# A change to a kernel

A Trainium2 kernel in Tile for eight cores. Each change is traced through the code before it is run; then its result is given, and at the end why.

## The inputs

From the reference program:

~~~python
kernel_name = 'mk_adj_preln_d4_adj_r2_cc2d4e'
~~~

The reference program's inputs, by name, type and shape, before any split over the cores:

~~~text
x: bfloat16 [8, 1024, 128]
adj: bfloat16 [8, 1024, 1024]
L0_gnn_eps: bfloat16 [1]
L0_gnn_W1: bfloat16 [128, 256]
L0_gnn_b1: bfloat16 [256]
L0_gnn_W2: bfloat16 [256, 128]
L0_gnn_b2: bfloat16 [128]
L1_gnn_W: bfloat16 [128, 128]
L1_gnn_b: bfloat16 [128]
L2_gnn_W_q: bfloat16 [128, 128]
L2_gnn_W_k: bfloat16 [128, 128]
L2_gnn_W_v: bfloat16 [128, 128]
L2_gnn_W_e: bfloat16 [8, 1]
L2_gnn_W_o: bfloat16 [128, 128]
L3_gnn_W: bfloat16 [4, 128, 128]
L3_gnn_w1: bfloat16 [4, 128]
L3_gnn_b1: bfloat16 [4]
L3_gnn_w2: bfloat16 [4, 128]
L3_gnn_b2: bfloat16 [4]
L3_gnn_alpha: bfloat16 [4]
L3_gnn_bias: bfloat16 [4, 128]
~~~

## The kernel

This version passes the check below.

~~~python
import concourse.bass as bass
import concourse.tile as tile
from concourse import mybir
from concourse.masks import make_identity
from concourse.kernels.custom_comms.mesh import tile_mesh_allgather_device
F32 = mybir.dt.float32
BF = mybir.dt.bfloat16
ALU = mybir.AluOpType
ACT = mybir.ActivationFunctionType
AX = mybir.AxisListType
P = 128
NT = 8
N = 1024
D = 128
HW = 512
def input_shard_spec():
    core = ("core_a", "core_b", "hbm")
    return {"x": (core, None, None), "adj": (core, None, None)}
def kernel(tc, ins, outs):
    nc = tc.nc
    out = outs[0]
    from contextlib import ExitStack
    with ExitStack() as st:
        cp = st.enter_context(tc.tile_pool(name="const", bufs=1))
        wk = st.enter_context(tc.tile_pool(name="work", bufs=2))
        sm = st.enter_context(tc.tile_pool(name="small", bufs=4))
        ps = st.enter_context(tc.tile_pool(name="psum", bufs=1, space=bass.MemoryType.PSUM))
        ET_ = mybir.EngineType
        body(ExitStack, gather, tc, nc, ins, out, cp, wk, sm, ps, lambda: tc.manual_schedule(engines={ET_.PE, ET_.Activation, ET_.DVE}))
def body(ExitStack, send, tc, nc, ins, out, cp, wk, sm, ps, manual):
    V, S, G, T = nc.vector, nc.scalar, nc.gpsimd, nc.tensor
    def big(dt=F32, shape=None):
        return ps.tile(shape or [P, 1024], dt, name="S", tag="S", bufs=3)
    def small(dt=F32, shape=None, tag=None):
        return ps.tile(shape or [P, 512], dt, name="A", tag="A", bufs=2)
    idb = cp.tile([P, P], BF, name="idb")
    make_identity(nc, idb[:])
    ones = cp.tile([P, P], BF, name="ones")
    G.memset(ones[:], 1.0)
    epsc = cp.tile([P, 1], F32, name="epsc")
    V.memset(epsc[:], 1e-5)
    wrm = cp.tile([P, HW], BF, name="wrm")
    V.memset(wrm[:], 0.001)
    S.preload_act_table_set("natural_log_exp_and_others")
    xb = cp.tile([P, NT, D], BF, name="xb", tag="xb")
    xin = ins["x"][0].rearrange("(a p b) d -> p a b d", a=2, p=P, b=4)
    adj = ins["adj"][0].rearrange("(a p b) m -> a b p m", a=2, p=P, b=4)
    adjN = cp.tile([P, NT, N], BF, name="adjN", tag="adjN")
    W1 = cp.tile([P, 256], BF, name="W1")
    W2 = cp.tile([P, 2, D], BF, name="W2")
    L1W = cp.tile([P, D], BF, name="L1W")
    Wqkvo = cp.tile([P, 4, D], BF, name="Wqkvo")
    W3 = cp.tile([P, 4, D], BF, name="W3")
    sv = cp.tile([P, 23], BF, name="sv")
    b2 = cp.tile([P, D], BF, name="b2")
    l1b = cp.tile([P, D], BF, name="l1b")
    biasb = cp.tile([P, 512], BF, name="biasb")
    w12 = cp.tile([P, 2, 4], BF, name="w12")
    def ld(o, i):
        nc.sync.dma_start(out=o, in_=i)
    def lda(t):
        ld(adjN[:, t, :], adj[t // 4, t % 4])
    ld(xb[:].rearrange("p (a b) d -> p a b d", a=2), xin)
    lda(0)
    ld(sv[:, 0:1], ins["L0_gnn_eps"][:].partition_broadcast(P))
    lda(1)
    ld(sv[:, 1:3], ins["L0_gnn_b1"].rearrange("(k p) -> p k", p=P))
    lda(2)
    ld(b2[:], ins["L0_gnn_b2"][:].partition_broadcast(P))
    lda(3)
    ld(W1[:], ins["L0_gnn_W1"][:, :])
    lda(4)
    ld(W2[:], ins["L0_gnn_W2"].rearrange("(k p) d -> p k d", p=P))
    lda(5)
    lda(6)
    lda(7)
    ld(L1W[:], ins["L1_gnn_W"][:, :])
    for i, nm in enumerate(("q", "k", "v", "o")):
        ld(Wqkvo[:, i, :], ins["L2_gnn_W_" + nm][:, :])
    ld(l1b[:], ins["L1_gnn_b"][:].partition_broadcast(P))
    ld(sv[:, 3:11], ins["L2_gnn_W_e"].rearrange("h o -> (h o)").partition_broadcast(P))
    ld(sv[:, 11:15], ins["L3_gnn_alpha"][:].partition_broadcast(P))
    b12 = cp.tile([P, 8], BF, name="b12")
    G.memset(b12[:], 0.0)
    ld(b12[0:1, 0:4], ins["L3_gnn_b1"].rearrange("(o h) -> o h", o=1))
    ld(b12[1:2, 0:4], ins["L3_gnn_b2"].rearrange("(o h) -> o h", o=1))
    ld(W3[:], ins["L3_gnn_W"].rearrange("h f o -> f h o"))
    ld(w12[:, 0, :], ins["L3_gnn_w1"].rearrange("h o -> o h"))
    ld(w12[:, 1, :], ins["L3_gnn_w2"].rearrange("h o -> o h"))
    ld(biasb[:], ins["L3_gnn_bias"].rearrange("h o -> (h o)").partition_broadcast(P))
    xs = cp.tile([P, NT, D], F32, name="xs")
    def ln_bn1(src, t0, nt):
        bss = []
        for t in range(t0, t0 + nt):
            bs = sm.tile([P, 6], F32, name="bs", bufs=9)
            V.bn_stats(out=bs[:], in_=src[:, t, :])
            bss.append(bs)
        return bss
    def ln_ag(bss):
        mv = sm.tile([P, NT, 2], F32, name="mv")
        for k in range(len(bss)):
            V.bn_aggr(out=mv[:, k, :], in_=bss[k][:])
        return mv
    def ln_bn(src, t0, nt):
        return ln_ag(ln_bn1(src, t0, nt))
    def ln_rs(mv, nt):
        lnv = sm.tile([P, NT], F32, name="lnv")
        S.activation(lnv[:, :nt], mv[:, :nt, 1], ACT.Ln, bias=epsc[:])
        rs = sm.tile([P, NT], F32, name="rs")
        S.activation(rs[:, :nt], lnv[:, :nt], ACT.Exp, scale=-0.5)
        return rs
    def ln_nm(mv, rs, t0, nt, extra=None):
        if extra is not None:
            V.tensor_tensor(rs[:, :nt], rs[:, :nt], extra[:, t0:t0 + nt], op=ALU.mult)
        nm = sm.tile([P, NT], F32, name="nm")
        V.scalar_tensor_tensor(nm[:, :nt], mv[:, :nt, 0], -1.0, rs[:, :nt], op0=ALU.mult, op1=ALU.mult)
        return nm
    def ln_apply(dst, src, t0, nt, rs, nm, nact=2):
        ys = []
        for k in range(nt):
            t = t0 + k
            if k < nact:
                S.activation(dst[:, t, 0:D], src[:, t, :], ACT.Relu, bias=nm[:, k:k + 1], scale=rs[:, k:k + 1])
            else:
                y = sm.tile([P, D], F32, name="lny")
                V.tensor_scalar(y[:], src[:, t, :], rs[:, k:k + 1], nm[:, k:k + 1], op0=ALU.mult, op1=ALU.add)
                ys.append((t, y))
        for t, y in ys:
            V.tensor_scalar(dst[:, t, 0:D], y[:], 0.0, None, op0=ALU.max)
    h0 = cp.tile([P, NT, D], BF, name="h0", tag="hA")
    adjT = cp.tile([P, NT, N], BF, name="adjT")
    svf = cp.tile([P, 23], F32, name="svf")
    eps1, we, al = svf[:, 0:1], svf[:, 3:11], svf[:, 11:15]
    b1 = svf[:, 1:3]
    epsI = cp.tile([P, P], BF, name="epsI")
    weI = cp.tile([P, 8, P], BF, name="weI")
    wT = cp.tile([P, 5, D], BF, name="wT")
    o1 = cp.tile([P, 2, N], BF, name="o1", tag="zp")
    h1 = cp.tile([P, NT, D], BF, name="h1")
    h0T = cp.tile([P, N], BF, name="h0T", tag="h0T")
    deg = cp.tile([P, NT], F32, name="deg")
    dpos = cp.tile([P, NT], F32, name="dpos")
    dinv = cp.tile([P, NT], F32, name="dinv")
    amax = cp.tile([P, NT], BF, name="amax")
    G.tensor_copy(out=svf[:, 0:3], in_=sv[:, 0:3])
    G.tensor_tensor(xs[:], xb[:], b2[:].unsqueeze(1).to_broadcast([P, NT, D]), op=ALU.add)
    def colblk(a, t, b):
        return a[:, t, :].rearrange("p (a q b) -> p a b q", a=2, q=P, b=4)[:, b // 4, b % 4, :]
    def Tst(t):
        pt = small(BF, [P, NT, P])
        for b in range(NT):
            T.transpose(pt[:, b, :], colblk(adjN, t, b), idb[:])
        return pt
    def Tev(t, pt):
        if t % 2 == 0:
            S.copy(out=adjT[:, :, t * P:(t + 1) * P], in_=pt[:])
        else:
            V.tensor_copy(out=adjT[:, :, t * P:(t + 1) * P], in_=pt[:])
    pag = big()
    pdb = big(F32, [P, 2, 512])
    pcc = big(F32, [P, NT, D])
    def Ast(c):
        c0 = c * 256
        pa = pag[:, c0:c0 + 256]
        for m in range(NT):
            T.matmul(pa, lhsT=h0[:, m, :], rhs=adjT[:, m, c0:c0 + 256], start=(m == 0), stop=(m == NT - 1))
            if m < 2:
                T.matmul(pag[:, c0 + m * P:c0 + (m + 1) * P], lhsT=h0[:, 2 * c + m, :], rhs=epsI[:], start=False, stop=False, skip_group_check=True)
    def Aev(c):
        c0 = c * 256
        S.copy(out=h0T[:, c0:c0 + 256], in_=pag[:, c0:c0 + 256])
    def Dmm(c):
        for t in (2 * c, 2 * c + 1):
            for m in range(NT):
                T.matmul(pdb[:, 0, t:t + 1], lhsT=adjT[:, m, t * P:(t + 1) * P], rhs=ones[:, 0:1], start=(m == 0), stop=(m == NT - 1))
    def Dst():
        V.tensor_scalar(deg[:], pdb[:, 0, 0:NT], 1.0, None, op0=ALU.add)
        V.tensor_scalar(dpos[:], deg[:], 0.0, None, op0=ALU.is_gt)
        V.tensor_scalar(dinv[:], deg[:], 1e-18, None, op0=ALU.max)
        S.activation(dinv[:], dinv[:], ACT.Ln)
        S.activation(dinv[:], dinv[:], ACT.Exp, scale=-0.5)
    def Dfin():
        V.tensor_tensor(dinv[:], dinv[:], dpos[:], op=ALU.mult)
    def Bst(c):
        c0 = c * 256
        pa = pdb[:, 1, :].rearrange("p (k n) -> p k n", k=2)
        for k in range(2):
            T.matmul(pa[:, k, :], lhsT=W1[:, k * P:(k + 1) * P], rhs=h0T[:, c0:c0 + 256], start=True, stop=True)
        S.activation(o1[:, 0, c0:c0 + 256], pa[:, 0, :], ACT.Relu, bias=b1[:, 0:1])
        V.tensor_scalar(o1[:, 1, c0:c0 + 256], pa[:, 1, :], b1[:, 1:2], 0.0, op0=ALU.add, op1=ALU.max)
    def Cst(c):
        cs = slice(2 * c, 2 * c + 2)
        for t in (2 * c, 2 * c + 1):
            for k in range(2):
                T.matmul(pcc[:, t, :], lhsT=o1[:, k, t * P:(t + 1) * P], rhs=W2[:, k, :], start=(k == 0), stop=(k == 1))
        V.tensor_tensor(xs[:, cs, :], xs[:, cs, :], pcc[:, cs, :], op=ALU.add)
    def Mx(t):
        m1 = wk.tile([P, 512], BF, name="m1")
        V.tensor_tensor(m1[:], adjN[:, t, 0:512], adjN[:, t, 512:1024], op=ALU.max)
        m2 = wk.tile([P, 256], BF, name="m2")
        V.tensor_tensor(m2[:], m1[:, 0:256], m1[:, 256:512], op=ALU.max)
        V.reduce_max(amax[:, t:t + 1], m2[:], axis=AX.X)
    qkw = cp.tile([P, 2, 2, 4, 32], BF, name="qkw")
    G.memset(qkw[:], 0.0)
    wTr = wT[:].rearrange("p w (g h d) -> p w g h d", g=2, h=4)
    a1T = cp.tile([P, N], BF, name="a1T", tag="aggT")
    h2 = cp.tile([P, NT, D], BF, name="h2", tag="hA")
    h2T = cp.tile([P, N], BF, name="h2T")
    qk = cp.tile([P, 2, 2, N], BF, name="qk", tag="qk")
    vx = cp.tile([P, NT, 8, 17], BF, name="vx")
    maskT = cp.tile([P, NT, N], BF, name="maskT")
    def mask(j):
        V.tensor_scalar(maskT[:, j, :], adjT[:, j, :], 0.0, None, op0=ALU.not_equal)
    def warm(n, ps_):
        for _ in range(n):
            T.matmul(ps_, lhsT=wrm[:, 0:P], rhs=wrm[:], start=True, stop=True)
    def early():
        warm(8, pdb[:, 1, :])
        p0 = Tst(0)
        p1 = Tst(1)
        m0 = ln_bn(xb, 0, 4)
        s0 = ln_rs(m0, 4)
        m1 = ln_bn(xb, 4, 4)
        n0 = ln_nm(m0, s0, 0, 4)
        ln_apply(h0, xb, 0, 4, s0, n0)
        s1 = ln_rs(m1, 4)
        warm(2, pdb[:, 1, :])
        Tev(0, p0)
        n1 = ln_nm(m1, s1, 4, 4)
        Tev(1, p1)
        ln_apply(h0, xb, 4, 4, s1, n1)
        p2 = Tst(2)
        p3 = Tst(3)
        V.scalar_tensor_tensor(epsI[:], idb[:], eps1, idb[:], op0=ALU.mult, op1=ALU.add)
        Tev(2, p2)
        Tev(3, p3)
        Ast(0)
        p4 = Tst(4)
        Aev(0)
        p5 = Tst(5)
        Tev(4, p4)
        Tev(5, p5)
        Bst(0)
        Ast(1)
        p6 = Tst(6)
        Aev(1)
        Cst(0)
        p7 = Tst(7)
        Tev(6, p6)
        Tev(7, p7)
        Bst(1)
        bA = ln_bn1(xs, 0, 2)
        Ast(2)
        Aev(2)
        Cst(1)
        Dmm(0)
        Bst(2)
        bA += ln_bn1(xs, 2, 2)
        Ast(3)
        Aev(3)
        Dmm(1)
        Cst(2)
        Bst(3)
        Dmm(2)
        Dmm(3)
        bB = ln_bn1(xs, 4, 2)
        Dst()
        mA = ln_ag(bA)
        sA = ln_rs(mA, 4)
        Dfin()
        Cst(3)
        nA = ln_nm(mA, sA, 0, 4, dinv)
        pw = small(BF, [P, NT, P])
        T.transpose(pw[:, 4, :], L1W[:], idb[:])
        for i in range(4):
            T.transpose(pw[:, i, :], Wqkvo[:, i, :], idb[:])
        warm(5, pdb[:, 1, :])
        ln_apply(h1, xs, 0, 4, sA, nA, 3)
        bB += ln_bn1(xs, 6, 2)
        mB = ln_ag(bB)
        sB = ln_rs(mB, 4)
        S.copy(out=wT[:], in_=pw[:, 0:5, :])
        pa1 = big()
        def agg1(m):
            for nh in range(2):
                T.matmul(pa1[:, nh * HW:(nh + 1) * HW], lhsT=h1[:, m, :], rhs=adjT[:, m, nh * HW:(nh + 1) * HW], start=(m == 0), stop=(m == NT - 1))
            if m < 7:
                T.matmul(pa1[:, m * P:(m + 1) * P], lhsT=h1[:, m, :], rhs=idb[:], start=False, stop=False, skip_group_check=True)
            if m == 6:
                T.matmul(pa1[:, 7 * P:8 * P], lhsT=h1[:, 7, :], rhs=idb[:], start=False, stop=False, skip_group_check=True)
        for m in range(4):
            agg1(m)
        nB = ln_nm(mB, sB, 4, 4, dinv)
        ln_apply(h1, xs, 4, 4, sB, nB)
        for m in range(4, NT):
            agg1(m)
        V.tensor_scalar(qkw[:, 0, :, :, 0:16], wTr[:, 0], 0.25, None, op0=ALU.mult)
        V.tensor_copy(out=qkw[:, 1, :, :, 0:16], in_=wTr[:, 1])
        for j in range(5):
            mask(j)
        Mx(0)
        V.tensor_copy(out=a1T[:, 0:HW], in_=pa1[:, 0:HW])
        S.copy(out=a1T[:, HW:N], in_=pa1[:, HW:N])
        pl1 = big(F32, [P, NT, D])
        def W1st(hf):
            for t in range(hf * 4, hf * 4 + 4):
                T.matmul(pl1[:, t, :], lhsT=a1T[:, t * P:(t + 1) * P], rhs=wT[:, 4, :], start=True, stop=True)
        def l1t(hf, a, b, tmp=None):
            t0 = hf * 4
            if tmp is None:
                tmp = wk.tile([P, 4, D], F32, name="l1tmp", bufs=1)
            for t in range(t0 + a, t0 + b):
                V.scalar_tensor_tensor(tmp[:, t - t0, :], pl1[:, t, :], dinv[:, t:t + 1], l1b[:], op0=ALU.mult, op1=ALU.add)
            return tmp
        def l1x(hf, tmp):
            hs = slice(hf * 4, hf * 4 + 4)
            V.scalar_tensor_tensor(xs[:, hs, :], tmp[:], 0.0, xs[:, hs, :], op0=ALU.max, op1=ALU.add)
        W1st(0)
        t0_ = l1t(0, 0, 4)
        W1st(1)
        l1x(0, t0_)
        mA = ln_bn(xs, 0, 4)
        sA = ln_rs(mA, 4)
        warm(8, pdb[:, 1, :])
        t1_ = l1t(1, 0, 2)
        nA = ln_nm(mA, sA, 0, 4)
        ln_apply(h2, xs, 0, 4, sA, nA, 2)
        l1t(1, 2, 4, t1_)
        transpose_rows(h2T, h2, 0, 4)
        l1x(1, t1_)
        mB = ln_bn(xs, 4, 4)
        qkst(0, 0)
        sB = ln_rs(mB, 4)
        vst(0)
        nB = ln_nm(mB, sB, 4, 4)
        ln_apply(h2, xs, 4, 4, sB, nB, 2)
    G.tensor_copy(out=svf[:, 3:15], in_=sv[:, 3:15])
    for h in range(8):
        G.tensor_scalar(weI[:, h, :], idb[:], we[:, h:h + 1], None, op0=ALU.mult)
    G.memset(vx[:, :, :, 16:17], 1.0)
    def transpose_rows(dst, src, t0, nt, act=False):
        pt = small(BF, [P, NT, P])
        for t in range(t0, t0 + nt):
            T.transpose(pt[:, t - t0, :], src[:, t, 0:D], idb[:])
        (S.copy if act else V.tensor_copy)(out=dst[:, t0 * P:(t0 + nt) * P], in_=pt[:, :nt, :].rearrange("p a b -> p (a b)"))
    def qkst(hf, g, ws_=(0, 1)):
        sl = slice(hf * HW, (hf + 1) * HW)
        for w in ws_:
            pa = small()
            T.matmul(pa[:], lhsT=qkw[:, w, g].rearrange("p h d -> p (h d)"), rhs=h2T[:, sl], start=True, stop=True)
            if w == 0:
                V.tensor_copy(out=qk[:, g, 0, sl], in_=pa[:])
            else:
                S.copy(out=qk[:, g, 1, sl], in_=pa[:])
    def vst(hf):
        pa = small(F32, [P, 4, 8, 16])
        for q in range(4):
            t = hf * 4 + q
            T.matmul(pa[:, q].rearrange("p h d -> p (h d)"), lhsT=h2T[:, t * P:(t + 1) * P], rhs=wT[:, 2, :], start=True, stop=True)
        V.tensor_copy(out=vx[:, hf * 4:hf * 4 + 4, :, 0:16], in_=pa[:])
    amd = cp.tile([P, NT, P], BF, name="amd", tag="zm")
    amB = cp.tile([P, N], BF, name="amB", tag="h0T")
    dfT = cp.tile([P, NT, N], BF, name="dfT", tag="adjN")
    MT = cp.tile([P, NT, N], BF, name="MT")
    ET = cp.tile([P, NT, N], BF, name="ET")
    W3T = cp.tile([P, 4, D], BF, name="W3T")
    ww1 = cp.tile([P, 4, P], BF, name="ww1")
    ww1f = cp.tile([P, 4], F32, name="ww1f")
    ww2 = cp.tile([P, 8], BF, name="ww2")
    rcA = cp.tile([P, 4, 16], F32, name="rcA")
    okf = cp.tile([P, 2, 4, 8], BF, name="okf")
    okr = cp.tile([P, 2, 4, 16], BF, name="okr")
    flag = cp.tile([P, 1], mybir.dt.int32, name="flag")
    fsq = cp.tile([P, 2, 4, 8], F32, name="fsq")
    w3s = cp.tile([P, 4, D], BF, name="w3s")
    w3a = cp.tile([P, 4, D], BF, name="w3a")
    oma = cp.tile([P, 4], F32, name="oma")
    i4 = cp.tile([P, 4, P], BF, name="i4")
    G.tensor_copy(out=i4[:], in_=idb[:].unsqueeze(1).to_broadcast([P, 4, P]))
    row0 = cp.tile([P, P], BF, name="row0")
    G.memset(row0[:], 0.0)
    G.memset(row0[0:1, :], 1.0)
    qI = cp.tile([P, P], BF, name="qI")
    h3 = cp.tile([P, NT, D + 1], BF, name="h3")
    G.memset(h3[:, :, D:D + 1], 1.0)
    h3T = cp.tile([P, N], BF, name="h3T")
    fts = cp.tile([P, NT, 4, D + 1], BF, name="fts")
    rB = cp.tile([P, 4, N], BF, name="rB")
    tj = cp.tile([P, NT, 4], F32, name="tj")
    vj = cp.tile([P, NT, 4], F32, name="vj")
    def w3prep1():
        pw = small(BF, [P, NT, P])
        for h in range(4):
            T.transpose(pw[:, h, :], W3[:, h, :], idb[:])
        V.tensor_copy(out=W3T[:], in_=pw[:, 0:4, :])
    def w3prep2():
        pf = small(F32, [P, 2, 4])
        for w in range(2):
            for h in range(4):
                T.matmul(pf[:, w, h:h + 1], lhsT=W3T[:, h, :], rhs=w12[:, w, h:h + 1], start=True, stop=True)
        V.tensor_copy(out=ww1f[:], in_=pf[:, 0, :])
        V.tensor_copy(out=ww2[:, 0:4], in_=pf[:, 1, :])
        V.tensor_copy(out=ww2[:, 4:8], in_=pf[:, 0, :])
        G.tensor_copy(out=ww1[:], in_=ww1f[:].unsqueeze(2).to_broadcast([P, 4, P]))
    def w3prep3():
        V.tensor_scalar(oma[:], al, -1.0, 1.0, op0=ALU.mult, op1=ALU.add)
        for h in range(4):
            V.tensor_scalar(w3s[:, h, :], W3[:, h, :], oma[:, h:h + 1], None, op0=ALU.mult)
    def w3prep4():
        for h in range(4):
            V.tensor_scalar(w3a[:, h, :], W3[:, h, :], al[:, h:h + 1], None, op0=ALU.mult)
        V.tensor_scalar(qI[:], idb[:], 0.25, None, op0=ALU.mult)
    def amx1():
        G.tensor_copy(out=amd[:], in_=amax[:].unsqueeze(2).to_broadcast([P, NT, P]))
    def amx2(hf):
        pm = small()
        for t in range(4):
            T.matmul(pm[:, t * P:(t + 1) * P], lhsT=amd[:, hf * 4 + t, :], rhs=idb[:], start=True, stop=True)
        V.tensor_copy(out=amB[:, hf * HW:(hf + 1) * HW], in_=pm[:])
    def dft(j):
        G.tensor_tensor(dfT[:, j, :], adjT[:, j, :], amB[:], op=ALU.subtract)
    def mtq(j):
        S.activation(MT[:, j, 0:HW], dfT[:, j, 0:HW], ACT.Exp, scale=1e9)
    fill = {}
    def at(step, f):
        fill.setdefault(step, []).append(f)
    at(0, lambda: transpose_rows(h2T, h2, 4, 4, act=True))
    at(1, lambda: qkst(1, 0, (1,)))
    at(2, lambda: vst(1))
    at(1, lambda: mask(5))
    at(2, lambda: (mask(6), mask(7)))
    at(3, lambda: qkst(0, 1, (0,)))
    at(4, lambda: qkst(0, 1, (1,)))
    at(6, lambda: qkst(1, 1, (1,)))
    at(8, lambda: qkst(1, 0, (0,)))
    at(10, lambda: qkst(1, 1, (0,)))
    for i, st_ in enumerate((3, 4, 5, 7, 9, 11, 13)):
        at(st_, lambda t=1 + i: Mx(t))
    at(7, w3prep1)
    at(9, w3prep2)
    at(9, w3prep3)
    at(12, w3prep4)
    at(14, amx1)
    at(16, lambda: amx2(0))
    at(17, lambda: (amx2(1), [dft(j) for j in range(NT)]))
    for j in range(4):
        at(22 + j, lambda j=j: mtq(j))
    for i in range(5):
        at(27 + i, lambda i=i: prework(i // 2, i % 2, True))
    def epilogue(ih, att):
        t0 = ih * 4
        last = ih == 1
        ts = slice(t0, t0 + 4)
        cs = slice(t0 * P, (t0 + 4) * P)
        pt = small(BF, [P, NT, P])
        for q in range(4):
            T.transpose(pt[:, q, :], att[:, q, :], idb[:])
        yield
        aT = wk.tile([P, 4, P], BF, name="aT", bufs=1)
        V.tensor_copy(out=aT[:], in_=pt[:, 0:4, :])
        yield
        po = small(F32, [P, 4, D])
        for q in range(4):
            T.matmul(po[:, q, :], lhsT=aT[:, q, :], rhs=wT[:, 3, :], start=True, stop=True)
        yield
        V.tensor_tensor(xs[:, ts, :], xs[:, ts, :], po[:], op=ALU.add)
        yield
        mv = ln_bn(xs, t0, 4)
        yield
        yield
        rs = ln_rs(mv, 4)
        yield
        nm = ln_nm(mv, rs, t0, 4)
        ln_apply(h3, xs, t0, 4, rs, nm, 2 if last else 0)
        G.tensor_scalar(xs[:, ts, :], xs[:, ts, :], -1.0, None, op0=ALU.add)
        yield
        pt = small(BF, [P, NT, P])
        for q in range(4):
            T.transpose(pt[:, q, :], h3[:, t0 + q, 0:D], idb[:])
        yield
        V.tensor_copy(out=h3T[:, cs], in_=pt[:, 0:4, :].rearrange("p a b -> p (a b)"))
        yield
        pf2 = small(F32, [P, 4, 8])
        for q in range(4):
            T.matmul(pf2[:, q, :], lhsT=h3T[:, (t0 + q) * P:(t0 + q + 1) * P], rhs=ww2[:], start=True, stop=False)
            T.matmul(pf2[:, q, :], lhsT=ones[:], rhs=b12[:], start=False, stop=True)
        if last:
            prb = [big(F32, [P, 2, 512]) for _ in range(2)]
            for h in range(4):
                T.matmul(prb[h // 2][:, h % 2, :], lhsT=ww1[:, h, :], rhs=h3T[:, cs], start=True, stop=True)
        yield
        S.activation(vj[:, ts, :], pf2[:, :, 0:4], ACT.Exp, scale=0.2)
        S.activation(tj[:, ts, :], pf2[:, :, 0:4], ACT.Exp, scale=0.8)
        V.tensor_copy(out=fsq[:, ih], in_=pf2[:])
        V.tensor_copy(out=fts[:, ts, :, D:D + 1], in_=vj[:, ts, :].unsqueeze(3))
        yield
        if last:
            pfb = [big(F32, [P, 2, 512])]
        for h in range(4):
            if not last:
                pp = small(F32, [P, 512])
                T.matmul(pp[:], lhsT=ww1[:, h, :], rhs=h3T[:, cs], start=True, stop=True)
                yield
                S.activation(rB[:, h, cs], pp[:], ACT.Exp, scale=0.8)
                yield
        for q in range(4):
            t = t0 + q
            if last:
                if q == 2:
                    yield
                    S.activation(rB[:, 0:2, cs], prb[0][:], ACT.Exp, scale=0.8)
                    S.activation(rB[:, 2:4, cs], prb[1][:], ACT.Exp, scale=0.8)
                    yield
                    pfb.append(big(F32, [P, 2, 512]))
                pp = pfb[q // 2][:, q % 2, :]
            else:
                pt_ = small(F32, [P, 512])
                pp = pt_[:]
            T.matmul(pp, lhsT=h3T[:, t * P:(t + 1) * P], rhs=w3a[:].rearrange("p h d -> p (h d)"), start=True, stop=True)
            if not last:
                yield
                V.tensor_tensor(fts[:, t, :, 0:D], pp.rearrange("p (h d) -> p h d", h=4), vj[:, t, :].unsqueeze(2).to_broadcast([P, 4, D]), op=ALU.mult)
                yield
        if last:
            yield
            for q in range(4):
                V.tensor_tensor(fts[:, t0 + q, :, 0:D], pfb[q // 2][:, q % 2, :].rearrange("p (h d) -> p h d", h=4), vj[:, t0 + q, :].unsqueeze(2).to_broadcast([P, 4, D]), op=ALU.mult)
            yield
    def unit_u(ih, h, jp):
        isl = slice(ih * HW, (ih + 1) * HW)
        u = wk.tile([P, 2, 512], BF, name="u", tag="e", bufs=4)
        for k in range(2):
            V.tensor_scalar(u[:, k, :], rB[:, h, isl], tj[:, jp * 2 + k, h:h + 1], 1.0, op0=ALU.mult, op1=ALU.max)
        return u
    def unit_w(ih, jp, u, name, tag, bufs, pool=False):
        isl = slice(ih * HW, (ih + 1) * HW)
        w = wk.tile([P, 2, 512], BF, name=name, tag=tag, bufs=bufs)
        (G if pool else V).tensor_tensor(w[:], u[:], MT[:, jp * 2:jp * 2 + 2, isl], op=ALU.mult)
        return w
    pre = {}
    def prework(h, jp, pool=False):
        pre[h, jp] = unit_w(0, jp, unit_u(0, h, jp), "wa", "wa", 8, pool)
    ysave = nc.dram_tensor("ysave", [P, 4 * D], BF)
    mst = ExitStack()
    if True:
        mst.enter_context(manual())
        early()
        xsave = nc.dram_tensor("xsave", [P, NT * D], F32)
        nc.sync.dma_start(out=xsave[:, :], in_=xs[:].rearrange("p t d -> p (t d)"))
        pends = []
        epi = None
        cur = {}
        def flush_av():
            ih, g, j, ws = pends.pop(0)
            if j == 0:
                cur["pA"] = small(F32, [P, 4, 4, 17])
                if g == 0:
                    cur["att"] = wk.tile([P, 4, D], BF, name="att", bufs=1)
            pA, att = cur["pA"], cur["att"]
            for hh in range(4):
                for it in range(4):
                    T.matmul(pA[:, it, hh, :], lhsT=ws[hh // 2][:, hh % 2, it * P:(it + 1) * P], rhs=vx[:, j, g * 4 + hh, :], start=(j == 0 and hh == 0 and it == 0), stop=(j == NT - 1), skip_group_check=True)
            return (ih, g, pA, att) if j == NT - 1 else None
        def normalise(ih, g, pA, att):
            rc = rcA[:, ih * 2 + g, :].rearrange("p (a h o) -> p a h o", a=4, o=1)
            V.reciprocal(rc, pA[:, :, :, 16:17])
            V.tensor_tensor(att[:, :, g * 64:(g + 1) * 64].rearrange("p a (h d) -> p a h d", h=4), pA[:, :, :, 0:16], rc.to_broadcast([P, 4, 4, 16]), op=ALU.mult)
        step = 0
        s6 = [big(F32, [P, 2, 512]) for _ in range(3)]
        def bank(n):
            n %= 6
            return s6[n // 2][:, n % 2, :]
        for ih in range(2):
            isl = slice(ih * HW, (ih + 1) * HW)
            for g in range(2):
                for j in range(NT):
                    prs = [bank(4 * step + hh) for hh in range(4)]
                    for hh in range(4):
                        T.matmul(prs[hh], lhsT=weI[:, g * 4 + hh, :], rhs=adjT[:, j, isl], start=True, stop=False)
                    for hh in range(4):
                        r = 32 * hh
                        T.matmul(prs[hh], lhsT=qk[r:r + 32, g, 1, j * P:(j + 1) * P], rhs=qk[r:r + 32, g, 0, isl], start=False, stop=True, tile_position=(r, 0))
                    done = flush_av() if len(pends) == 2 else None
                    if epi is not None:
                        next(epi, None)
                    ws = []
                    for pr in range(2):
                        e = wk.tile([P, 2, 512], BF, name="e", tag="e", bufs=4)
                        for k in range(2):
                            S.activation(e[:, k, :], prs[pr * 2 + k], ACT.Exp)
                        w = wk.tile([P, 2, 512], BF, name="w", tag="w", bufs=6)
                        V.tensor_tensor(w[:], e[:], maskT[:, j, isl].unsqueeze(1).to_broadcast([P, 2, 512]), op=ALU.mult)
                        ws.append(w)
                    pends.append((ih, g, j, ws))
                    if epi is not None and next(epi, 1) == 1:
                        epi = None
                    if done:
                        normalise(*done)
                        if done[1] == 1:
                            epi = epilogue(done[0], done[3])
                            cur["skip"] = True
                    for f in fill.get(step, []):
                        f()
                    if cur.pop("skip", False):
                        pass
                    step += 1
                    if done and done[1] == 1:
                        first = epi
                        def lead(gen):
                            yield
                            yield from gen
                        epi = lead(first)
        flush_av()
        for _ in epi or ():
            pass
        normalise(*flush_av())
        epi = epilogue(1, cur["att"])
        def mt(j):
            sl_ = slice(0, N) if j >= 4 else slice(HW, N)
            S.activation(MT[:, j, sl_], dfT[:, j, sl_], ACT.Exp, scale=1e9)
        todo = [(h, jp) for h in range(4) for jp in range(2)][5:]
        next(epi)
        for j in range(6):
            mt(j)
        next(epi)
        next(epi)
        wps = big(F32, [P, 2, 512])
        warm(8, wps[:, 0, :])
        u0 = unit_u(0, *todo[0])
        next(epi)
        next(epi)
        next(epi)
        next(epi)
        pre[todo[0]] = unit_w(0, todo[0][1], u0, "wa", "wa", 8)
        next(epi)
        next(epi)
        u1 = unit_u(0, *todo[1])
        next(epi)
        next(epi)
        pre[todo[1]] = unit_w(0, todo[1][1], u1, "wa", "wa", 8)
        next(epi)
        u2 = unit_u(0, *todo[2])
        pre[todo[2]] = unit_w(0, todo[2][1], u2, "wa", "wa", 8)
        next(epi)
        next(epi)
        mt(6)
        mt(7)
        for _ in epi:
            pass
        base = cp.tile([P, NT, 4, D], BF, name="base", tag="qk")
        gs = {}
        GT = cp.tile([P, N], BF, name="GT", tag="aggT")
        yb = cp.tile([P, NT, D], BF, name="yb", tag="xb")
        off = [0, 129, 512, 641]
        for j in range(NT):
            S.activation(ET[:, j, :], dfT[:, j, :], ACT.Exp)
        def view4(pz):
            return pz[:].rearrange("p (b f) -> p b f", b=2)[:, :, 0:258].rearrange("p b (q f) -> p b q f", q=2)
        def g1(ih):
            pg = big()
            gs["pg", ih] = pg
            for j in range(NT):
                for q in range(4):
                    t = ih * 4 + q
                    T.matmul(pg[:, off[q]:off[q] + 129], lhsT=ET[:, j, t * P:(t + 1) * P], rhs=h3[:, j, :], start=(j == 0 and q in (0, 2)), stop=(j == NT - 1), skip_group_check=True)
        def g2(ih):
            pg = gs["pg", ih]
            rg = sm.tile([P, 2, 2, 1], F32, name="rg")
            V.reciprocal(rg[:], view4(pg)[:, :, :, 128:129])
            gn = wk.tile([P, 4, D], BF, name="gn", bufs=1)
            V.tensor_tensor(gn[:].rearrange("p (b q) d -> p b q d", b=2), view4(pg)[:, :, :, 0:128], rg[:].to_broadcast([P, 2, 2, 128]), op=ALU.mult)
            gs["gn", ih] = gn
        def g3(ih):
            pt = small(BF, [P, NT, P])
            for q in range(4):
                T.transpose(pt[:, q, :], gs["gn", ih][:, q, :], idb[:])
            S.copy(out=GT[:, ih * HW:(ih + 1) * HW], in_=pt[:, 0:4, :].rearrange("p a b -> p (a b)"))
        def g4(ih, q):
            t = ih * 4 + q
            pb = small()
            T.matmul(pb[:], lhsT=GT[:, t * P:(t + 1) * P], rhs=w3s[:].rearrange("p h d -> p (h d)"), start=True, stop=False)
            T.matmul(pb[:], lhsT=row0[:], rhs=biasb[:], start=False, stop=False)
            T.matmul(pb[:], lhsT=h3T[:, t * P:(t + 1) * P], rhs=i4[:].rearrange("p h d -> p (h d)"), start=False, stop=True)
            S.copy(out=base[:, t].rearrange("p h d -> p (h d)"), in_=pb[:])
        zps = {}
        gd = {}
        def chk1():
            G.tensor_tensor(fsq[:], fsq[:], fsq[:], op=ALU.mult)
            G.tensor_scalar(okf[:], fsq[:], 784.0, None, op0=ALU.is_le)
            G.tensor_scalar(okr[:, 0], rcA[:], 1e30, None, op0=ALU.is_le)
            G.tensor_scalar(okr[:, 1], rcA[:], 1e-30, None, op0=ALU.is_ge)
        def chk2():
            pf = small(F32, [P, 256])
            T.matmul(pf[:, 0:64], lhsT=ones[:], rhs=okf[:].rearrange("p a q c -> p (a q c)"), start=True, stop=True)
            T.matmul(pf[:, 64:192], lhsT=ones[:], rhs=okr[:].rearrange("p a q c -> p (a q c)"), start=True, stop=True)
            gd["pf"] = pf
        def chk3():
            tot = sm.tile([P, 1], F32, name="tot")
            V.reduce_sum(tot[0:1, :], gd["pf"][0:1, 0:192], axis=AX.X)
            V.tensor_copy(out=flag[0:1, :], in_=tot[0:1, :])
        def fin1(ih, h):
            pz = zps["pz", ih, h]
            sc = sm.tile([P, 2, 2, 1], F32, name="sc")
            V.reciprocal(sc[:], view4(pz)[:, :, :, 128:129])
            zs = wk.tile([P, 4, D], BF, name="zs", bufs=3)
            for q in range(4):
                S.activation(zs[:, q, :], pz[:, off[q]:off[q] + 128], ACT.Copy, scale=sc[:, q // 2, q % 2, :])
            zps["zs", ih, h] = zs
        def fin2(ih, h):
            z = wk.tile([P, 4, D], BF, name="z")
            V.tensor_tensor(z[:], zps["zs", ih, h][:], base[:, ih * 4:ih * 4 + 4, h, :], op=ALU.add)
            ez = wk.tile([P, 4, D], BF, name="ez")
            S.activation(ez[:], z[:], ACT.Exp)
            zps["z", ih, h], zps["ez", ih, h] = z, ez
        def fin3(ih, h):
            if h == 0:
                zps["p"] = cp.tile([P, 4, 4, D], BF, name="zp", tag="zp", bufs=1)
                zps["m"] = cp.tile([P, 4, 4, D], BF, name="zm", tag="zm", bufs=1)
                zps["y"] = small()
            zp, zm, py = zps["p"], zps["m"], zps["y"]
            V.tensor_scalar(zp[:, h], zps["z", ih, h][:], 0.0, None, op0=ALU.max)
            V.tensor_scalar(zm[:, h], zps["ez", ih, h][:], 1.0, None, op0=ALU.min)
            T.matmul(py[:], lhsT=qI[:], rhs=zp[:, h].rearrange("p q d -> p (q d)"), start=(h == 0), stop=False)
            T.matmul(py[:], lhsT=qI[:], rhs=zm[:, h].rearrange("p q d -> p (q d)"), start=False, stop=(h == 3))
            if h == 3:
                V.tensor_tensor(yb[:, ih * 4:ih * 4 + 4, :], xs[:, ih * 4:ih * 4 + 4, :], py[:].rearrange("p (q d) -> p q d", q=4), op=ALU.add)
        cnt = {}
        def main1(ih, h, jp):
            if (ih, h) not in cnt:
                cnt[ih, h] = 0
                zps["pz", ih, h] = big()
            n_ = cnt[ih, h]
            cnt[ih, h] += 1
            pz = zps["pz", ih, h]
            w = W[ih, h, jp]
            for k in range(2):
                j = jp * 2 + k
                for q in range(4):
                    T.matmul(pz[:, off[q]:off[q] + 129], lhsT=w[:, k, q * P:(q + 1) * P], rhs=fts[:, j, h, :], start=(n_ == 0 and k == 0 and q in (0, 2)), stop=(n_ == 3 and k == 1), skip_group_check=True)
        def slow():
            aN = dfT
            for t in range(NT):
                nc.sync.dma_start(out=aN[:, t, :], in_=adj[t // 4, t % 4])
            nc.sync.dma_start(out=xs[:].rearrange("p t d -> p (t d)"), in_=xsave[:, :])
            qs_ = base[:].rearrange("p t h d -> p (t h d)").rearrange("p (g w n) -> p g w n", g=2, w=2)
            for g in range(2):
                for w in range(2):
                    for hf in range(2):
                        sl = slice(hf * HW, (hf + 1) * HW)
                        pa = small()
                        T.matmul(pa[:], lhsT=qkw[:, w, g].rearrange("p h d -> p (h d)"), rhs=h2T[:, sl], start=True, stop=True)
                        V.tensor_copy(out=qs_[:, g, w, sl], in_=pa[:])
            ap_, es, eT, xt = rB[:, 0, :], rB[:, 1, :], rB[:, 2, :], rB[:, 3, :]
            scb = MT[:].rearrange("p t n -> p (t n)").bitcast(F32).rearrange("p (q n) -> p q n", q=4)
            bd = scb[:, 3, :]
            turn = [0]
            att = h2
            def scol():
                turn[0] += 1
                return scb[:, turn[0] % 2, :]
            def soft_av(sc, rhs, m):
                mx = sm.tile([P, 1], F32, name="mx")
                V.reduce_max(mx[:], sc, axis=AX.X)
                V.tensor_scalar(mx[:], mx[:], -1.0, None, op0=ALU.mult)
                ef = es
                ssum = sm.tile([P, 1], F32, name="ssum")
                S.activation(ef, sc, ACT.Exp, bias=mx[:], accum_out=ssum[:])
                V.reciprocal(ssum[:], ssum[:])
                pt = small(BF, [P, NT, P])
                for j in range(NT):
                    T.transpose(pt[:, j, :], ef[:, j * P:(j + 1) * P], idb[:])
                V.tensor_copy(out=eT, in_=pt[:].rearrange("p a b -> p (a b)"))
                po = small()
                for j in range(NT):
                    T.matmul(po[:, 0:m], lhsT=eT[:, j * P:(j + 1) * P], rhs=rhs(j), start=(j == 0), stop=(j == NT - 1))
                return po, ssum
            def natural(t):
                V.tensor_copy(out=ap_.rearrange("p (a b q) -> p a b q", a=2, b=4), in_=aN[:, t, :].rearrange("p (a q b) -> p a b q", a=2, q=P, b=4))
            for t in range(NT):
                natural(t)
                V.tensor_scalar(bd, ap_, 0.0, -1e30, op0=ALU.is_equal, op1=ALU.mult)
                for h in range(8):
                    g, r = h // 4, 32 * (h % 4)
                    sc = scol()
                    for hf in range(2):
                        hs = slice(hf * HW, (hf + 1) * HW)
                        pss = small()
                        T.matmul(pss[:], lhsT=qs_[r:r + 32, g, 0, t * P:(t + 1) * P], rhs=qs_[r:r + 32, g, 1, hs], start=True, stop=True, tile_position=(r, 0))
                        V.scalar_tensor_tensor(sc[:, hs], ap_[:, hs], we[:, h:h + 1], pss[:], op0=ALU.mult, op1=ALU.add)
                    V.tensor_tensor(sc, sc, bd, op=ALU.add)
                    po, rc = soft_av(sc, lambda j: vx[:, j, h, 0:16], 16)
                    V.tensor_scalar(att[:, t, h * 16:(h + 1) * 16], po[:, 0:16], rc[:], None, op0=ALU.mult)
            for hf in range(2):
                ts = slice(hf * 4, hf * 4 + 4)
                pt = small(BF, [P, NT, P])
                for q in range(4):
                    T.transpose(pt[:, q, :], att[:, hf * 4 + q, :], idb[:])
                aT = xt[:, 0:HW].rearrange("p (q d) -> p q d", q=4)
                V.tensor_copy(out=aT, in_=pt[:, 0:4, :])
                po = small(F32, [P, 4, D])
                for q in range(4):
                    T.matmul(po[:, q, :], lhsT=aT[:, q, :], rhs=wT[:, 3, :], start=True, stop=True)
                V.tensor_tensor(xs[:, ts, :], xs[:, ts, :], po[:], op=ALU.add)
                mv = ln_bn(xs, hf * 4, 4)
                rs = ln_rs(mv, 4)
                nm = ln_nm(mv, rs, hf * 4, 4)
                ln_apply(h3, xs, hf * 4, 4, rs, nm, 4)
                V.tensor_scalar(xs[:, ts, :], xs[:, ts, :], -1.0, None, op0=ALU.add)
                pt = small(BF, [P, NT, P])
                for q in range(4):
                    T.transpose(pt[:, q, :], h3[:, hf * 4 + q, 0:D], idb[:])
                V.tensor_copy(out=h3T[:, hf * HW:(hf + 1) * HW], in_=pt[:, 0:4, :].rearrange("p a b -> p (a b)"))
            f1c = sm.tile([P, NT, 4], F32, name="f1c", bufs=1)
            pf = small(F32, [P, NT, 4])
            for t in range(NT):
                T.matmul(pf[:, t, :], lhsT=h3T[:, t * P:(t + 1) * P], rhs=ww2[:, 4:8], start=True, stop=False)
                T.matmul(pf[:, t, :], lhsT=ones[:], rhs=b12[:, 0:4], start=False, stop=True)
            V.tensor_copy(out=f1c[:], in_=pf[:])
            w2r = ww1
            V.tensor_copy(out=w2r[:], in_=ww2[:, 0:4].unsqueeze(2).to_broadcast([P, 4, P]))
            amf = sm.tile([P, NT], F32, name="amf", bufs=1)
            V.tensor_copy(out=amf[:], in_=amax[:])
            for t in range(NT):
                pa = small()
                T.matmul(pa[:], lhsT=h3T[:, t * P:(t + 1) * P], rhs=w3a[:].rearrange("p h d -> p (h d)"), start=True, stop=True)
                V.tensor_copy(out=fts[:, t, :, 0:D], in_=pa[:].rearrange("p (h d) -> p h d", h=4))
            for t in range(NT):
                pg = small()
                for j in range(NT):
                    T.matmul(pg[:, 0:129], lhsT=ET[:, j, t * P:(t + 1) * P], rhs=h3[:, j, :], start=(j == 0), stop=(j == NT - 1))
                rg = sm.tile([P, 1], F32, name="ssum")
                V.reciprocal(rg[:], pg[:, 128:129])
                V.tensor_scalar(xt[:, 0:D], pg[:, 0:D], rg[:], None, op0=ALU.mult)
                pt = small(BF, [P, NT, P])
                T.transpose(pt[:, 0, :], xt[:, 0:D], idb[:])
                V.tensor_copy(out=GT[:, t * P:(t + 1) * P], in_=pt[:, 0, :])
                g4(t // 4, t % 4)
            for t in range(NT):
                natural(t)
                V.tensor_scalar(bd, ap_, amf[:, t:t + 1], 1e9, op0=ALU.subtract, op1=ALU.mult)
                ya = scb[:, 2, 0:D]
                for h in range(4):
                    sc = scol()
                    for hf in range(2):
                        hs = slice(hf * HW, (hf + 1) * HW)
                        pss = small()
                        T.matmul(pss[:], lhsT=w2r[:, h, :], rhs=h3T[:, hs], start=True, stop=True)
                        V.tensor_scalar(sc[:, hs], pss[:], f1c[:, t, h:h + 1], None, op0=ALU.add)
                    V.scalar_tensor_tensor(sc, sc, 0.2, sc, op0=ALU.mult, op1=ALU.max)
                    V.tensor_tensor(sc, sc, bd, op=ALU.add)
                    po, rc = soft_av(sc, lambda j: fts[:, j, h, 0:D], D)
                    z = sm.tile([P, D], F32, name="zsl", tag="lny")
                    V.scalar_tensor_tensor(z[:], po[:, 0:D], rc[:], base[:, t, h, :], op0=ALU.mult, op1=ALU.add)
                    z2 = sm.tile([P, D], F32, name="z2", tag="lny")
                    V.tensor_scalar(z2[:], z[:], 0.0, None, op0=ALU.min)
                    S.activation(z2[:], z2[:], ACT.Exp)
                    V.scalar_tensor_tensor(z[:], z[:], 0.0, z2[:], op0=ALU.max, op1=ALU.add)
                    V.scalar_tensor_tensor(ya, z[:], 0.25, ya if h else xs[:, t, :], op0=ALU.mult, op1=ALU.add)
                V.tensor_copy(out=yb[:, t, :], in_=ya)
            V.memset(MT[:], 1.0)
            V.memset(rB[:], 1.0)
            nc.sync.dma_start(out=ysave[:, :], in_=yb[:, 4:8, :].rearrange("p t d -> p (t d)"))
        W = {(0, h, jp): pre[h, jp] for h in range(4) for jp in range(2)}
        U0 = [(0, 1, 2, 1), (0, 0, 2, 0), (0, 0, 3, 0), (0, 1, 3, 0), (0, 3, 2, 1), (0, 2, 2, 0), (0, 2, 3, 0), (0, 3, 3, 0)]
        U1 = [(0, 0, 1), (0, 1, 0), (1, 0, 1), (0, 2, 0), (0, 3, 0), (2, 0, 1), (1, 1, 0), (3, 0, 1), (1, 2, 0), (1, 3, 0), (2, 1, 0), (2, 2, 0), (2, 3, 0), (3, 1, 0), (3, 2, 0), (3, 3, 0)]
        units = U0 + [(1,) + u_ for u_ in U1]
        ev = {}
        def at3(pos, f, *a_):
            ev.setdefault(pos, []).append(lambda: f(*a_))
        at3(1, main1, 0, 0, 0)
        at3(1, main1, 0, 0, 1)
        at3(2, main1, 0, 0, 2)
        at3(3, main1, 0, 0, 3)
        at3(3, main1, 0, 1, 0)
        at3(3, main1, 0, 1, 1)
        at3(4, main1, 0, 1, 3)
        at3(4, main1, 0, 1, 2)
        at3(5, fin1, 0, 0)
        at3(5, g1, 0)
        at3(2, chk1)
        at3(6, chk2)
        at3(7, chk3)
        at3(6, fin1, 0, 1)
        at3(6, main1, 0, 2, 0)
        at3(6, main1, 0, 2, 1)
        at3(6, main1, 0, 2, 2)
        at3(7, g2, 0)
        at3(7, main1, 0, 2, 3)
        at3(8, main1, 0, 3, 0)
        at3(8, main1, 0, 3, 1)
        at3(8, g3, 0)
        at3(9, fin1, 0, 2)
        at3(9, main1, 0, 3, 3)
        at3(9, main1, 0, 3, 2)
        for q in range(4):
            at3(9, g4, 0, q)
        at3(10, g1, 1)
        at3(11, fin2, 0, 0)
        at3(11, fin1, 0, 3)
        at3(12, fin3, 0, 0)
        at3(12, fin2, 0, 1)
        at3(12, g2, 1)
        at3(13, fin3, 0, 1)
        at3(13, fin2, 0, 2)
        at3(13, g3, 1)
        at3(14, fin3, 0, 2)
        at3(14, fin2, 0, 3)
        at3(15, fin3, 0, 3)
        for q in range(4):
            at3(15 + q // 2, g4, 1, q)
        p0 = len(U0)
        last_pos = {}
        for i, (h, jp, pool) in enumerate(U1):
            p_ = p0 + i + 1
            if not pool:
                at3(p_, main1, 1, h, jp)
                last_pos[h] = p_
        for h in range(4):
            p_ = last_pos[h]
            at3(p_, main1, 1, h, 0)
            d_ = 2 if h < 3 else 1
            at3(p_ + d_, fin1, 1, h)
            at3(p_ + d_ + 1 + (h < 3), fin2, 1, h)
            at3(p_ + d_ + 2 + (h < 3), fin3, 1, h)
        pu = None
        n = 0
        while n < len(units) or pu is not None or ev:
            if n < len(units):
                u_ = units[n]
                nu = (u_, unit_u(*u_[:3]))
            else:
                nu = None
            if pu is not None:
                (ih, h, jp, pool), u = pu
                W[ih, h, jp] = unit_w(ih, jp, u, "wb", "wa", 8, True) if pool and ih else unit_w(ih, jp, u, "w3", "w", 6, bool(pool))
            pu = nu
            for f in ev.pop(n, []):
                f()
            if n == 16:
                mst.close()
                good = nc.values_load(flag[0:1, 0:1], min_val=0, max_val=24576)
                with tc.If(good != 24576, preferred_fallthrough_block=False):
                    slow()
                every = cp.tile([P, 2, 8, 4 * D], BF, name="every", tag="adjN")
                send(tc, nc, out, yb, every, 0)
                mst.enter_context(manual())
            n += 1
    mst.close()
    with tc.If(good != 24576, preferred_fallthrough_block=False):
        nc.sync.dma_start(out=yb[:, 4:8, :].rearrange("p t d -> p (t d)"), in_=ysave[:, :])
    send(tc, nc, out, yb, every, 1)
def gather(tc, nc, out, yb, every, a):
    with tc.collective(replica_groups=[list(range(8))], shared_outs=[every[:, a]], sems=1) as cc:
        inc = cc.remote_dma_broadcast_einops(every[:, a], yb[:, a * 4:a * 4 + 4, :].rearrange("p t d -> p (t d)"), remote_sem=cc.sems[0], repeat="R P F -> S P R F")
        cc.wait_inc(cc.sems[0], inc, acquire=[every[:, a]])
    ov = out.rearrange("r (a p b) d -> a p r (b d)", a=2, p=P, b=4)
    for r in range(2):
        nc.sync.dma_start(out=ov[a][:, r * 4:r * 4 + 4], in_=every[:, a, r * 4:r * 4 + 4])
~~~

## The check

Each version is built for the chip and then run in the instruction-level simulator with its race detector on. The run must end, and the outputs must be finite and agree with the reference within bounds. A version can fail by a data race, a semaphore race, a deadlock, NaN or inf, wrong values, a read of memory that it has not written, or a refusal by the build. The simulator fills memory that was never written with NaN and refuses most reads of bytes that still belong to an earlier tile. Tile gives a tile its slot at its first write; tiles of one tag take their slots in the order in which the code first writes them, while other ready work may be reordered; a deadlock over slots is found when the kernel is built. The race detector takes semaphore waits and drains, with what follows from them, as order. Queue order serves between TensorE's matmuls and transposes, except in the row-tile case below; on another engine it does not order a compute instruction's write after an earlier compute instruction's read, whatever the distance. It also counts as data races, when nothing orders them, two engines on one PSUM bank and 32-partition quadrant, reads included; two matmuls from different row tiles of one tiling mode into one bank and quadrant; and two Pool instructions in which different Q7 cores both read or both write the same 16 partitions, the cores being counted from each operand's start partition. A wait on an engine's compute instruction covers its earlier compute instructions. Most reads of SBUF or PSUM bytes last written under another tensor's name are refused, padding included.

## Change 1, to the kernel above

~~~diff
--- before.py
+++ after.py
@@ -13,6 +13,7 @@
 N = 1024
 D = 128
 HW = 512
+YA = 514
 def input_shard_spec():
     core = ("core_a", "core_b", "hbm")
     return {"x": (core, None, None), "adj": (core, None, None)}
@@ -540,7 +541,6 @@
     pre = {}
     def prework(h, jp, pool=False):
         pre[h, jp] = unit_w(0, jp, unit_u(0, h, jp), "wa", "wa", 8, pool)
-    ysave = nc.dram_tensor("ysave", [P, 4 * D], BF)
     mst = ExitStack()
     if True:
         mst.enter_context(manual())
@@ -650,7 +650,8 @@
         base = cp.tile([P, NT, 4, D], BF, name="base", tag="qk")
         gs = {}
         GT = cp.tile([P, N], BF, name="GT", tag="aggT")
-        yb = cp.tile([P, NT, D], BF, name="yb", tag="xb")
+        yb = cp.tile([P, 2, YA], BF, name="yb", tag="xb")
+        G.memset(yb[:, 0, 4 * D:YA], 0.0)
         off = [0, 129, 512, 641]
         for j in range(NT):
             S.activation(ET[:, j, :], dfT[:, j, :], ACT.Exp)
@@ -697,7 +698,7 @@
         def chk3():
             tot = sm.tile([P, 1], F32, name="tot")
             V.reduce_sum(tot[0:1, :], gd["pf"][0:1, 0:192], axis=AX.X)
-            V.tensor_copy(out=flag[0:1, :], in_=tot[0:1, :])
+            V.tensor_scalar(yb[0:1, 0, 4 * D:4 * D + 1], tot[0:1, :], 24576.0, None, op0=ALU.is_equal)
         def fin1(ih, h):
             pz = zps["pz", ih, h]
             sc = sm.tile([P, 2, 2, 1], F32, name="sc")
@@ -723,7 +724,7 @@
             T.matmul(py[:], lhsT=qI[:], rhs=zp[:, h].rearrange("p q d -> p (q d)"), start=(h == 0), stop=False)
             T.matmul(py[:], lhsT=qI[:], rhs=zm[:, h].rearrange("p q d -> p (q d)"), start=False, stop=(h == 3))
             if h == 3:
-                V.tensor_tensor(yb[:, ih * 4:ih * 4 + 4, :], xs[:, ih * 4:ih * 4 + 4, :], py[:].rearrange("p (q d) -> p q d", q=4), op=ALU.add)
+                V.tensor_tensor(yb[:, ih, 0:4 * D].rearrange("p (q d) -> p q d", q=4), xs[:, ih * 4:ih * 4 + 4, :], py[:].rearrange("p (q d) -> p q d", q=4), op=ALU.add)
         cnt = {}
         def main1(ih, h, jp):
             if (ih, h) not in cnt:
@@ -856,10 +857,7 @@
                     S.activation(z2[:], z2[:], ACT.Exp)
                     V.scalar_tensor_tensor(z[:], z[:], 0.0, z2[:], op0=ALU.max, op1=ALU.add)
                     V.scalar_tensor_tensor(ya, z[:], 0.25, ya if h else xs[:, t, :], op0=ALU.mult, op1=ALU.add)
-                V.tensor_copy(out=yb[:, t, :], in_=ya)
-            V.memset(MT[:], 1.0)
-            V.memset(rB[:], 1.0)
-            nc.sync.dma_start(out=ysave[:, :], in_=yb[:, 4:8, :].rearrange("p t d -> p (t d)"))
+                V.tensor_copy(out=yb[:, t // 4, (t % 4) * D:(t % 4 + 1) * D], in_=ya)
         W = {(0, h, jp): pre[h, jp] for h in range(4) for jp in range(2)}
         U0 = [(0, 1, 2, 1), (0, 0, 2, 0), (0, 0, 3, 0), (0, 1, 3, 0), (0, 3, 2, 1), (0, 2, 2, 0), (0, 2, 3, 0), (0, 3, 3, 0)]
         U1 = [(0, 0, 1), (0, 1, 0), (1, 0, 1), (0, 2, 0), (0, 3, 0), (2, 0, 1), (1, 1, 0), (3, 0, 1), (1, 2, 0), (1, 3, 0), (2, 1, 0), (2, 2, 0), (2, 3, 0), (3, 1, 0), (3, 2, 0), (3, 3, 0)]
@@ -937,22 +935,25 @@
             for f in ev.pop(n, []):
                 f()
             if n == 16:
-                mst.close()
-                good = nc.values_load(flag[0:1, 0:1], min_val=0, max_val=24576)
-                with tc.If(good != 24576, preferred_fallthrough_block=False):
-                    slow()
-                every = cp.tile([P, 2, 8, 4 * D], BF, name="every", tag="adjN")
-                send(tc, nc, out, yb, every, 0)
-                mst.enter_context(manual())
+                every = cp.tile([P, 8, YA + 4 * D], BF, name="every", tag="adjN")
+                eA = every[:].rearrange("p r f -> p (r f)")[:, 0:8 * YA].rearrange("p (r f) -> p r f", r=8)
+                eB = every[:].rearrange("p r f -> p (r f)")[:, 8 * YA:8 * (YA + 4 * D)].rearrange("p (r f) -> p r f", r=8)
+                send(tc, nc, out, yb[:, 0, :], eA, 0)
+            if n == 22:
+                tot = sm.tile([P, 1], F32, name="tot")
+                V.reduce_sum(tot[0:1, :], eA[0:1, :, 4 * D:4 * D + 1].rearrange("p r o -> p (r o)"), axis=AX.X)
+                V.tensor_copy(out=flag[0:1, :], in_=tot[0:1, :])
             n += 1
     mst.close()
-    with tc.If(good != 24576, preferred_fallthrough_block=False):
-        nc.sync.dma_start(out=yb[:, 4:8, :].rearrange("p t d -> p (t d)"), in_=ysave[:, :])
-    send(tc, nc, out, yb, every, 1)
-def gather(tc, nc, out, yb, every, a):
-    with tc.collective(replica_groups=[list(range(8))], shared_outs=[every[:, a]], sems=1) as cc:
-        inc = cc.remote_dma_broadcast_einops(every[:, a], yb[:, a * 4:a * 4 + 4, :].rearrange("p t d -> p (t d)"), remote_sem=cc.sems[0], repeat="R P F -> S P R F")
-        cc.wait_inc(cc.sems[0], inc, acquire=[every[:, a]])
+    good = nc.values_load(flag[0:1, 0:1], min_val=0, max_val=8)
+    with tc.If(good != 8, preferred_fallthrough_block=False):
+        slow()
+        send(tc, nc, out, yb[:, 0, :], eA, 0)
+    send(tc, nc, out, yb[:, 1, 0:4 * D], eB, 1)
+def gather(tc, nc, out, src, dst, a):
+    with tc.collective(replica_groups=[list(range(8))], shared_outs=[dst], sems=1) as cc:
+        inc = cc.remote_dma_broadcast_einops(dst, src, remote_sem=cc.sems[0], repeat="R P F -> S P R F")
+        cc.wait_inc(cc.sems[0], inc, acquire=[dst])
     ov = out.rearrange("r (a p b) d -> a p r (b d)", a=2, p=P, b=4)
     for r in range(2):
-        nc.sync.dma_start(out=ov[a][:, r * 4:r * 4 + 4], in_=every[:, a, r * 4:r * 4 + 4])
+        nc.sync.dma_start(out=ov[a][:, r * 4:r * 4 + 4], in_=dst[:, r * 4:r * 4 + 4, 0:4 * D])
~~~

### Trace

1. The hunks in order.
 - `YA = 514` is a new constant.
 - `ysave`, a DRAM tensor, is removed.
 - `yb` becomes `[P, 2, YA]`, tag "xb", with a Pool memset of columns 512 and 513 of half 0.
 - `chk3` writes a 0/1 value into `yb[0:1, 0, 512:513]` and no longer writes `flag`.
 - `fin3` writes `yb[:, ih, 0:512]`.
 - The end of `slow()` writes the new `yb` layout and loses two memsets and the store to `ysave`.
 - At `n == 16`, the load of `flag`, the `If` with `slow()` and the `mst` close and reopen are gone. `every` becomes `[P, 8, 1026]`, tag "adjN", with views `eA` and `eB`, and the first gather is issued there.
 - At `n == 22`, DVE sums eight flags out of `eA` into `flag`.
 - After the loop come `values_load`, then the `If` with `slow()` and a repeated gather, then the second gather.
 - `gather` takes its source and destination as arguments.

2. Shapes of `every`. One partition holds 8*1026 = 8208 elements. `eA` takes 0 to 8*514 = 4112, and `eB` takes 4112 to 8*(514+512) = 8208, which is eight rows of 512. The two views are disjoint and end exactly at the tile's end. The slot "adjN" grows from 16384 to 16416 bytes and "xb" from 2048 to 2080, so growth is tiny.

3. The new `yb` bytes. The memset covers columns 512 and 513 on all partitions. `chk3` at position 7 overwrites column 512 of partition 0, and `fin3(0, 3)` at position 15 has written columns 0:512. All 514 source columns therefore have a writer under the name `yb` before the gather at 16. Is Pool's memset ordered with the DVE write to the same byte? They touch one tile, and Tile tracks write after write. The slot needs `xb` to be finished: its last readers are in `early()` (`ln_apply(h0, xb, 4, 4, ...)`) and the Pool add into `xs`. Nothing later names `xb`, in `slow()` included.

4. Flag arithmetic. `chk2` makes 64 + 128 = 192 columns, each a sum over 128 partitions of 0/1, so a good core totals 192*128 = 24576, which is exact in fp32. `is_equal` gives 1.0, exact in bf16. Eight such values sum to 8.0, which matches `good != 8` and `max_val=8`. Each core sums the same eight flags, so all cores take the same branch and the repeated gather inside the `If` has all its partners. The column read `eA[0:1, :, 512:513]` is data that the gather delivered. `flag` has one writer before `values_load`.

5. Removed waits. The old `If` ran at `n == 16`, before `every` existed. `slow()` then overwrote `MT` and `rB`, hence the closing memsets. Now `slow()` runs after the last `unit_u` and `unit_w`, so those memsets have no reader left. `ysave` kept the half-1 result from being overwritten by the later `fin3(1, 3)`. Now `slow()` follows that instruction, so the value stays.

6. What does `slow()` still touch after moving? Taking its tiles by tag:
 - `base` (tag "qk") is the last tile of that tag.
 - `GT` ("aggT") is also last.
 - `h2` ("hA") is the later of two.
 - `MT`, `rB`, `ET`, `h3`, `fts`, `vx`, `qkw` and `amax` have their own tags.
 - `aN = dfT` is the exception: `dfT = cp.tile([P, NT, N], BF, name="dfT", tag="adjN")`.

7. Tag "adjN" lies in `cp`, opened with `bufs=1`. It has one slot and three tiles: `adjN`, `dfT` and `every`. First writes in code order: `adjN` by `lda(0)`, `dfT` by `dft(0)` in fill step 17, and `every` by the gather at `n == 16` of the last loop. A slot passes on only after the release of the earlier tile, and that release depends on all of that tile's accessors.

8. Accessors of `dfT` in the new version: `dft`, `mtq`, `mt`, the eight `ET` exponentials, and then, inside `slow()`, `nc.sync.dma_start(out=aN[:, t, :], ...)` for t = 0 to 7. Both calls of `natural(t)` read it too, the last one in the final t loop. `slow()` is traced after `mst.close()`, following the `n == 16` gather. The release of `dfT` therefore falls after the `If`.

9. Could the release come earlier because the branch is rarely taken? The `If` is decided at run time, but its instructions are traced at build, and the block is scheduled as one unit. Its accesses count as accesses to `dfT`. In the old order, `slow()` came before `every = cp.tile(...)` was first written, so the release preceded the claim.

10. Following the cycle:
 - The first gather writes `eA`, so it needs the "adjN" slot.
 - The slot needs the release of `dfT`, which needs the `If` block holding `slow()`.
 - That block needs `good`, from `values_load(flag[0:1, 0:1], ...)`.
 - `flag` is written at `n == 22` from `tot`, which is summed from `eA[0:1, :, 512:513]`.
 - `eA` is filled by the first gather.

 No reordering opens this ring, since each link is a data or slot dependency. Even without the flag link, the second gather into the same `every` also follows `slow()`.

11. Remaining places. The pool "small" now has a second tile named "tot", with four slots, so no contention shows. The gather is issued inside the manual schedule of PE, Activation and DVE. Its own instructions run elsewhere, and how the collective helper behaves there is not among the printed lines. In the repeated gather, `dst` is again `eA`. The ordering of a peer's second write against this core's reads would rest on the collective's own handshake, which is not printed either. Neither is reached before step 10.

12. Weighing. The sizes, flag sums and `yb` bytes hold. The fault is that `dfT` stays in use through `slow()` while `every` must take its only slot earlier, and `slow()` waits on data from `every`. It is certain on every schedule and does not depend on the branch outcome. The forecast is a slot deadlock, found while the kernel is built.

Verdict before the run: it deadlocks (chance of passing: 4 in 100).

### Result

The version deadlocked.

~~~text
concourse.bass_interp.DeadlockException: Deadlock detected!
Tile every_2657 (needed by I-2659, InstRemoteDMABroadcastHostgenTriggerAnt from kernel.py::954) is waiting for a slot of tag 'adjN' of pool 'const' (bufs=1); all of that tag's slots are held by dfT_199.
If the tiles on a line above must be live at the same time, raise bufs= for their tag or give some of them another tag.
Core 0, ins I-2661, InstRemoteDMABroadcastHostgenTriggerAnt from kernel.py::955 deadlocked waiting for instruction I-2659, InstRemoteDMABroadcastHostgenTriggerAnt from kernel.py::954 to complete in instruction I-2661
Core 0, ins I-2662, InstRemoteWaitInc from kernel.py::956 deadlocked waiting for instruction I-2661, InstRemoteDMABroadcastHostgenTriggerAnt from kernel.py::955 to complete in instruction I-2662
Core 0, ins I-2662, InstRemoteWaitInc from kernel.py::956 deadlocked waiting for instruction I-2659, InstRemoteDMABroadcastHostgenTriggerAnt from kernel.py::954 to start in instruction I-2662
Core 0, ins I-2663, InstDMACopy from kernel.py::959 deadlocked waiting for instruction I-2662, InstRemoteWaitInc from kernel.py::956 to complete in instruction I-2663
Core 0, ins I-2664, InstDMACopy from kernel.py::959 deadlocked waiting for instruction I-2662, InstRemoteWaitInc from kernel.py::956 to complete in instruction I-2664
Core 0, ins I-2784, InstTensorReduce from kernel.py::944 deadlocked waiting for instruction I-2662, InstRemoteWaitInc from kernel.py::956 to complete in instruction I-2784
Core 0, ins I-2785, InstTensorCopy from kernel.py::945 deadlocked waiting for instruction I-2784, InstTensorReduce from kernel.py::944 to complete in instruction I-2785
Core 0, ins I-2787, InstTensorScalarPtr from kernel.py::534 deadlocked waiting for instruction I-2785, InstTensorCopy from kernel.py::945 to start in instruction I-2787
Core 0, ins I-2788, InstTensorScalarPtr from kernel.py::534 deadlocked waiting for instruction I-2787, InstTensorScalarPtr from kernel.py::534 to start 
~~~

## Trying a fix

Steps 6 to 10 found it. In the message `every_2657`, needed by I-2659 (line 954), wants the one 'adjN' slot held by `dfT_199`; I-2784 and I-2785 wait behind I-2662. `slow()` must stage elsewhere: `maskT` has the shape, its own tag and no later reader.

~~~diff
--- before.py
+++ after.py
@@ -740,5 +740,5 @@
                     T.matmul(pz[:, off[q]:off[q] + 129], lhsT=w[:, k, q * P:(q + 1) * P], rhs=fts[:, j, h, :], start=(n_ == 0 and k == 0 and q in (0, 2)), stop=(n_ == 3 and k == 1), skip_group_check=True)
         def slow():
-            aN = dfT
+            aN = maskT
             for t in range(NT):
                 nc.sync.dma_start(out=aN[:, t, :], in_=adj[t // 4, t % 4])
~~~

The last accesses of `dfT` become the `mt` and `ET` exponentials, traced before the first gather, so its release no longer depends on `slow()` or `flag`. `maskT` is 16384 bytes per partition already allocated, so no space is added, and its mask readers precede the branch. The remaining risk is what the deadlock hid: a gather inside the manual schedule, a repeated gather inside an `If`, and 1028-byte source rows. These seem more likely to hold than not. Chance of passing: 70 in 100.

The patched version passed the check.

The run confirms that moving the staging to `maskT` frees the slot, and that no other fault shows in the run the check made. It does not prove the repeated gather, since whether the branch was taken is not printed; the patched version was not run on a chip. The patch cures the fault that the message reports and keeps the whole change.

## Why change 1 failed

A tile takes its slot at its first write, as the check's text says, and a later tile gets that slot only after every accessor of the earlier one is done, which is Tile's release. Accesses inside an `If` count, whether or not the branch is taken.

In the passing kernel `slow()` stood before the first write of `every`, so the reuse of `dfT` was sound there. Change 1 moved `slow()` past that write and made it wait for `flag`, which is summed from `eA`, so `dfT` could not be released before `every` was filled.

On a chip. The build stops while the instructions are being ordered, so no program exists and nothing reaches a chip.

The trace in hindsight. Steps 7, 8, 9 and the ring listed in step 10 decided it. One remark in step 10 is false as support: "Even without the flag link, the second gather into the same `every` also follows `slow()`". That gather claims no slot, since the first gather already holds it, so it closes no ring. Two other links would close one without the flag. `slow()` writes the half of `yb` that the first gather reads, and the repeated gather inside the `If`, scheduled as one unit with `slow()`, writes `eA` again after the first gather.

The recounts of bytes and flags hold. Step 11 left the collective's handshake to unprinted lines. The patched version keeps those gathers and passes, but whether its run took the branch is not printed, so the ordering of the repeated gather stays open. The message adds what the trace left out: DVE work after the flag copy is stuck as well.

To carry over. When a block is moved later past the first write of a tile that must take over a slot, list every tile the block touches, aliases such as `aN = dfT` included, and look for the earlier holder of that slot. If the block touches it and also waits, directly or through other work, for anything that needs the new tile, the kernel deadlocks.
